# A change to a kernel

A Trainium2 kernel in raw Bass. Each change is traced through the code before it is run; then its result is given, and at the end why.

## The inputs

The reference program's inputs, by name, type and shape:

~~~text
x: float32 [50000, 64]
src: int32 [25000]
dst: int32 [25000]
edge_attr_16: float32 [25000, 16]
edge_attr_3: float32 [25000, 3]
edge_type_8: int32 [25000]
node_type_2: int32 [50000]
L0_gnn_W: float32 [4, 16, 64]
L0_gnn_W_edge: float32 [4, 16, 16]
L0_gnn_a: float32 [4, 48]
L0_gnn_ln_scale: float32 [64]
L0_gnn_ln_bias: float32 [64]
L1_gnn_We1: float32 [129, 64]
L1_gnn_be1: float32 [64]
L1_gnn_We2: float32 [64, 64]
L1_gnn_be2: float32 [64]
L1_gnn_Wa: float32 [64, 1]
L1_gnn_ba: float32 [1]
L1_gnn_Wn1: float32 [128, 64]
L1_gnn_bn1: float32 [64]
L1_gnn_Wn2: float32 [64, 64]
L1_gnn_bn2: float32 [64]
L2_gnn_W_self: float32 [64, 64]
L2_gnn_W_groups: float32 [2, 64, 64]
L3_gnn_W_self: float32 [64, 64]
L3_gnn_b_self: float32 [64]
L3_gnn_W: float32 [8, 64, 64]
L3_gnn_att_src: float32 [8, 64]
L3_gnn_att_dst: float32 [8, 64]
L3_gnn_bias: float32 [8, 64]
~~~

## The kernel

This version passes the check below. Parts that the changes do not touch are left out, as marked.

~~~python
from contextlib import ExitStack
import concourse.bass as bass
from concourse import mybir
F32 = mybir.dt.float32
BF16 = mybir.dt.bfloat16
I32 = mybir.dt.int32
ALU = mybir.AluOpType
ACT = mybir.ActivationFunctionType
AX = mybir.AxisListType
N = 50000
E = 25000
D = 64
P = 125
EJ = E // P
NK = N // P
G = 4
CH = EJ // G
RING = 4
NG = 8
NCH = NK // NG
R = 8
H = 4
HF = 16
LO = 256
HB = 98
# ... lines 26 to 32 left out
        self.sem, self.n = sem, 0
# ... lines 34 to 39 left out
    def __init__(self, sem, per, base=0, g=None):
        self.sem, self.per, self.base, self.n, self.g = sem, per, base, 0, g
# ... lines 42 to 55 left out
    def sem(self, name):
        if name not in self.sems:
            self.sems[name] = self.ctx.enter_context(self.nc.semaphore(name))
        self.raised.append(self.sems[name])
        return self.sems[name]
    def once(self, name):
        return self.ctx.enter_context(self.nc.semaphore(name))
    def passed(self, eng):
        eng.sem_inc(self.sems["waits_passed"], 1)
# ... lines 65 to 67 left out
            def _(sp):
                for s in self.raised:
                    sp.sem_clear(s)
                sp.sem_clear(self.sems["waits_passed"])
        self.raised = []
    def sb(self, name, shape, dt=F32, ctx=None):
        t = (ctx or self.ctx).enter_context(self.nc.sbuf_tensor(name, shape, dt))
        return t
# ... lines 76 to 82 left out
    g.n1p, g.wn1x, g.wn1g, g.wn2p, g.n3p, g.n4p = [g.sb(n, [128, 128]) for n in
                                                   ("n1p", "wn1x", "wn1g", "wn2p", "n3p", "n4p")]
    g.bn1p = g.sb("bn1p", [128, 1])
    g.onesb = g.sb("onesb", [3, P], BF16)
# ... lines 87 to 99 left out
    g.label = g.sb("label", [P, NK])
def load_and_constants(g):
# ... lines 102 to 105 left out
    with ExitStack() as ctx:
        sb = lambda n, s, d=F32: g.sb(n, s, d, ctx)
# ... lines 108 to 127 left out
        with nc.Block() as block:
            @block.sync
            def _(sp):
                def load(dst, src, short=False):
                    L[0] += 16
                    sp.dma_start(dst, src, allow_slow_non_contiguous=short).then_inc(ld, 16)
# ... lines 134 to 175 left out
            def _(pool):
                pool_n.up(pool.memset(g.ones[:, :], 1.0))
                pool_n.up(pool.memset(g.ident[:, :], 0.0))
                pool_n.up(pool.memset(bd[:, :], 1.0))
                pool_n.up(pool.memset(shift[:, :], 0.0))
                pool_n.up(pool.iota(iot[:, :], pattern=[[1, LO]], base=0, channel_multiplier=0))
                pool_n.here(pool)
                pool_n.up(pool.affine_select(out=g.ident[:, :], in_=g.ident[:, :], compare_op=ALU.not_equal,
                                             fill=1.0, base=0, pattern=[[-1, 128]], channel_multiplier=1))
                pool_n.up(pool.affine_select(out=shift[:, :], in_=shift[:, :], compare_op=ALU.not_equal,
                                             fill=1.0, base=D, pattern=[[-1, 128]], channel_multiplier=1))
                pool_n.up(pool.affine_select(out=bd[:, :], in_=bd[:, :], compare_op=ALU.is_ge, fill=0.0, base=0,
                                             pattern=[[-HF, H]], channel_multiplier=1))
                pool_n.here(pool)
                pool_n.up(pool.affine_select(out=bd[:, :], in_=bd[:, :], compare_op=ALU.is_ge, fill=0.0,
                                             base=HF - 1, pattern=[[HF, H]], channel_multiplier=-1))
            steps = {}
            @block.vector
            def _(v):
# ... lines 195 to 296 left out
            def _(t):
                t.wait_ge(pc, PREP)
                t.wait_ge(ld, L[0])
                t.wait_ge(vc, steps["small"])
                t_n.up(t.transpose(ps[:, 0:D], wd[:, :, :].rearrange("p b i -> p (b i)"), g.ident[0:D, 0:D]))
                t_n.up(t.matmul(ps2[:, 0:2 * H], wd[:, :, :].rearrange("p b i -> p (b i)"),
                                abd[:, 0:2, :].rearrange("p k h -> p (k h)"), start=True, stop=True))
                t_n.up(t.matmul(ps3[0:P, 0:D], g.ones[0:D, 0:P], wea[:, :, :].rearrange("p h k -> p (h k)"),
                                start=True, stop=True))
                t.wait_ge(vc, steps["ps_free"])
                t_n.up(t.transpose(ps2[:, 0:D], wg2[:, :, :].rearrange("p g i -> p (g i)"), g.ident[0:D, 0:D]))
                t_n.up(t.transpose(ps[:, 0:D], ws2[:, :, :].rearrange("p b i -> p (b i)"), g.ident[0:D, 0:D]))
                t_n.up(t.matmul(ps3[:, 0:R], shift[:, :], u3[0:D, 0:R], start=True, stop=True))
def histogram(g):
    sem = g.sem
    onehot, used, filled, zeroed = sem("hist_onehot"), sem("hist_used"), sem("hist_filled"), sem("hist_zeros")
    vc, tc = sem("base_vector"), sem("base_tensor")
    with ExitStack() as ctx:
# ... lines 315 to 318 left out
        total = g.sb("row_total", [HB, 2, 2], F32, ctx)
        prev = g.sb("row_prev", [HB, 2, 2], F32, ctx)
        before = g.sb("before", [HB, HB], F32, ctx)
        cnt = [g.ps(f"count{s}", [HB, 512], F32, ctx) for s in range(2)]
        rows = g.ps("rows", [HB, 4], F32, ctx)
        with g.nc.Block() as block:
            @block.vector
            def _(v):
# ... lines 327 to 361 left out
            def _(pool):
                n = Count(g.sem("before_mask"))
                n.up(pool.memset(before[:, :], 1.0))
                n.here(pool)
                n.up(pool.affine_select(out=before[:, :], in_=before[:, :], compare_op=ALU.is_gt, fill=0.0,
                                        base=0, pattern=[[1, HB]], channel_multiplier=-1))
                g.before_sem = n.sem
                n.up(pool.memset(g.strict[:, :], 1.0))
                n.here(pool)
                n.up(pool.affine_select(out=g.strict[:, :], in_=g.strict[:, :], compare_op=ALU.is_gt, fill=0.0,
                                        base=0, pattern=[[1, P]], channel_multiplier=-1))
            @block.tensor
            def _(t):
                t.wait_ge(zeroed, 1)
                for s in range(2):
                    t.matmul(cnt[s][:, :], zero[:, 0:HB], zero[:, :], start=True, stop=False,
                             skip_group_check=True)
# ... lines 379 to 386 left out
                for s in range(2):
                    last = t.matmul(cnt[s][:, :], zero[:, 0:HB], zero[:, :], start=False, stop=True,
                                    skip_group_check=True)
# ... lines 390 to 396 left out
def rank_and_scatter(g):
    sem = g.sem
    two = lambda n: [sem(f"{n}{s}") for s in range(2)]
    onehot, placed, summed, looked = sem("rank_onehot"), sem("rank_placed"), sem("rank_summed"), sem("rank_looked")
    turned, turned_out, same, masked = sem("rank_turned"), sem("rank_turned_out"), sem("rank_same"), sem("rank_masked")
    table_up, table_out = two("table_up"), two("table_out")
    staged, sent = sem("rank_staged"), [g.once(f"rank_sent{b}") for b in range(2)]
    zeroed, cleared = sem("zero_rows_made"), sem("aggregates_cleared")
    RC = 4
    with ExitStack() as ctx:
# ... lines 407 to 422 left out
        with g.nc.Block() as block:
            @block.vector
            def _(v):
# ... lines 426 to 455 left out
            def _(t):
                for s in range(2):
                    t.matmul(tab_ps[s][:, :], g.ident[0:HB, 0:HB], g.base[:, s, :], start=True, stop=False,
                             skip_group_check=True).then_inc(table_up[s], 1)
                t.sem_inc(looked, 1)
                def turn(q, b):
                    for s in range(2):
                        for h in range(2):
                            last = t.transpose(t_ps[b][:, s, h, 0:P], hi[q][:, s, h * HB:(h + 1) * HB], g.identb[0:P, 0:P])
                    last.then_inc(turned, 1)
# ... lines 466 to 498 left out
            def _(a):
                def copy_turned(b):
                    part = t_ps[b][:, :, :, 0:P]
                    a.activation(hitb[b][:, :, :, :], part, ACT.Copy).then_inc(turned_out, 1)
                    a.activation(hit[b][:, :, :, :], part, ACT.Copy).then_inc(turned_out, 1)
                def copy_table(s, b):
                    a.activation(tab[s][b][:, :], tab_ps[s][:, :], ACT.Copy).then_inc(table_out[s], 1)
# ... lines 506 to 508 left out
                a.wait_ge(turned, 1)
                copy_turned(0)
                with a.Fori(0, EJ // RING) as i:
                    for q in range(RING):
                        j, b = i * RING + q, q % 2
                        a.wait_ge(looked, j + 1)
                        a.wait_ge(turned, j + 2)
# ... lines 516 to 520 left out
            def _(pool):
                n = LoopCount(staged, 6, g=g)
                with pool.Fori(0, EJ // (2 * RC)) as i:
                    for b in range(2):
# ... lines 525 to 527 left out
                        pool.wait_ge(sent[b], i * (32 * RC))
# ... lines 529 to 533 left out
                        for s in range(2):
                            for k in range(RC):
                                pool.indirect_dma_start(
# ... lines 537 to 539 left out
                                    bounds_check=E - 1, oob_is_err=False).then_inc(sent[b], 16)
                for b in range(2):
                    pool.wait_ge(sent[b], EJ * 16)
            @block.sync
            def _(sp):
                sp.wait_ge(zeroed, 1)
                for aggr in g.aggr:
                    sp.dma_start(aggr.rearrange("(p a k) d -> p a (k d)", p=P, k=512 // D),
                                 zero[:, :].unsqueeze(1).broadcast_to([P, NK * D // 512, 512])).then_inc(cleared, 16)
                sp.wait_ge(cleared, 16 * len(g.aggr))
def read_orders(g):
    ld, pc, vc = g.sem("orders_loaded"), g.sem("orders_pool"), g.sem("orders_vector")
    with ExitStack() as ctx:
# ... lines 553 to 557 left out
        with g.nc.Block() as block:
            @block.gpsimd
            def _(pool):
                for s in range(2):
                    pool.memset(nxt[s][:, :], -1.0).then_inc(pc, 1)
                    pool.memset(prv[s][:, :], -1.0).then_inc(pc, 1)
            @block.sync
            def _(sp):
                sp.wait_ge(pc, 4)
                for s, f in ((0, DST), (1, SRC)):
                    flat = g.sorted[s].rearrange("(p j) r -> p j r", p=P)
                    sp.dma_start(rec[s][:, :, :], flat).then_inc(ld, 16)
                    sp.dma_start(prv[s][1:P, :], flat[0:P - 1, EJ - 1, f:f + 1],
                                 allow_slow_non_contiguous=True).then_inc(ld, 16)
                    sp.dma_start(nxt[s][0:P - 1, :], flat[1:P, 0, f:f + 1],
                                 allow_slow_non_contiguous=True).then_inc(ld, 16)
            @block.vector
            def _(v):
                n = Count(vc)
                v.wait_ge(ld, 96)
                for s, f in ((0, DST), (1, SRC)):
# ... lines 579 to 587 left out
                    n.up(v.scalar_tensor_tensor(rowf[:, :], same[:, :], SKIP, key, ALU.mult, ALU.add))
                    if s == 0:
                        n.up(v.tensor_copy(g.goes_on[:, :], same[:, :]))
                    n.here(v)
                    n.up(v.tensor_copy(g.out_row[s][:, :], rowf[:, :]))
                    n.up(v.tensor_tensor_scan(g.open[s][:, :], g.cont[s][:, :], g.ones[0:P, 0:1].broadcast_to([P, EJ]),
                                              1.0, ALU.mult, ALU.mult))
                    n.here(v)
                n.up(v.tensor_copy(g.etype[:, :], rec[0][:, :, TYPE]))
                n.up(v.tensor_copy(g.radial[:, :], rec[1][:, :, RADIAL]))
                n.up(v.tensor_copy(g.attn[:, :, :], rec[0][:, :, ATT:ATT + H].rearrange("p j h -> p h j")))
                n.here(v)
def gather(pool, g, rows, table, i, b, c, idx, dst, free, ready, n, sides, width=D):
    pool.wait_ge(free, c + 1)
    g.passed(pool)
    for k in range(sides):
        n.up(pool.tensor_copy(idx[:, k, :], rows[:, k, bass.ds(c * G, G)]))
    n.here(pool, i)
    for t in range(G):
        for k in range(sides):
# ... lines 608 to 621 stand in the diff
    turned, turned_out, made, made_free = sem("turned"), sem("turned_out"), sem("made"), sem("made_free")
    hidden, hidden_out = [sem(f"hidden{k}") for k in range(3)], [sem(f"hidden_out{k}") for k in range(3)]
    diag_ready, msg_ready = sem("diag"), sem("msg")
    with ExitStack() as ctx:
        sb = lambda n, s, d=F32: g.sb(f"{n}_e1", s, d, ctx)
        ps = lambda n, s, d=F32: g.ps(f"{n}_e1", s, d, ctx)
        idx = [sb(f"idx{b}", [P, 2, G], I32) for b in range(2)]
        rows = [sb(f"rows{b}", [P, G, 2 * D]) for b in range(2)]
        xt = [sb(f"xt{b}", [128, G * P]) for b in range(2)]
        first, gate, msg = sb("first", [D, G * P]), sb("gate", [D, G * P]), sb("msg", [D, G * P])
        second = [sb(f"second{b}", [D, G * P]) for b in range(2)]
        diag = [sb(f"diag{b}", [P, G, P]) for b in range(2)]
        tp = [ps(f"tp{b}", [128, G * P]) for b in range(2)]
        h_ps = [ps(f"h{k}", [D, G * P]) for k in range(3)]
        out = [ps(f"out{b}", [P, G, D]) for b in range(2)]
        with g.nc.Block() as block:
            @block.gpsimd
            def _(pool):
                n = LoopCount(copied, 4, g=g)
                with pool.Fori(0, CH // 2) as i:
                    for b in range(2):
                        gather(pool, g, g.ends_of[1], g.feat[1], i, b, i * 2 + b, idx[b], rows[b], turned, row_ready, n, 2)
            @block.tensor
            def _(t):
                t.sem_inc(turned, 2)
                def turn(c, b, has):
                    o = 1 - b
                    if has(0):
                        t.wait_ge(row_ready[b], (c - b) * (16 * G) + 32 * G)
                        for k in range(G):
                            last = t.transpose(tp[b][:, k * P:(k + 1) * P], rows[b][:, k, :], g.ident[0:P, 0:P])
                        last.then_inc(turned, 1)
                    if has(-3):
                        t.wait_ge(msg_ready, c - 2)
                        g.passed(t)
                        if has(-5):
                            t.wait_ge(made_free, c - 4)
                            g.passed(t)
                        for k in range(G):
                            last = t.transpose(out[o][:, k, :], msg[:, k * P:(k + 1) * P], g.ident[0:D, 0:D])
                        last.then_inc(made, 1)
                    if has(-1):
                        t.wait_ge(hidden_out[0], c)
                        g.passed(t)
                        t.matmul(h_ps[1][:, :], g.w2[:, :], first[:, :], start=True, stop=True).then_inc(hidden[1], 1)
                    if has(-2):
                        t.wait_ge(hidden_out[1], c - 1)
                        g.passed(t)
                        t.matmul(h_ps[2][:, :], g.wa[:, :], second[b][:, :], start=True, stop=True).then_inc(hidden[2], 1)
                    if has(0):
                        t.wait_ge(turned_out, c + 1)
                        t.matmul(h_ps[0][:, :], g.w1a[:, :], xt[b][:, :], start=True, stop=False)
                        t.wait_ge(diag_ready, c + 1)
                        t.matmul(h_ps[0][:, :], g.w1r[:, :], diag[b][:, :, :].rearrange("p k e -> p (k e)"),
                                 start=False, stop=True).then_inc(hidden[0], 1)
                turns(t, CH, 6, turn, 0, CH + 2)
            @block.scalar
            def _(a):
                def turn(c, b, has):
                    o = 1 - b
                    if has(0):
                        a.wait_ge(turned, c + 3)
                        if has(-2):
                            a.wait_ge(hidden[0], c - 1)
                        a.activation(xt[b][:, :], tp[b][:, :], ACT.Copy).then_inc(turned_out, 1)
                    if has(-1):
                        a.wait_ge(hidden[1], c)
                        if has(-3):
                            a.wait_ge(msg_ready, c - 2)
                        a.activation(second[o][:, :], h_ps[1][:, :], ACT.Silu, bias=g.be2[:, 0:1]).then_inc(hidden_out[1], 1)
                    if has(-2):
                        a.wait_ge(hidden[2], c - 1)
                        a.activation(gate[:, :], h_ps[2][:, :], ACT.Sigmoid, bias=g.ba[:, 0:1]).then_inc(hidden_out[2], 1)
                    if has(0):
                        a.wait_ge(hidden[0], c + 1)
                        a.activation(first[:, :], h_ps[0][:, :], ACT.Silu, bias=g.be1[:, 0:1]).then_inc(hidden_out[0], 1)
                turns(a, CH, 6, turn, 0, CH + 1)
            @block.vector
            def _(v):
                def turn(c, b, has):
                    o = 1 - b
                    if has(1):
                        if has(-1):
                            v.wait_ge(hidden[0], c)
                        v.tensor_tensor(diag[o][:, :, :], g.ident[0:P, 0:P].unsqueeze(1).broadcast_to([P, G, P]),
                                        g.radial[:, bass.ds((c + 1) * G, G)].unsqueeze(2).broadcast_to([P, G, P]), ALU.mult
                                        ).then_inc(diag_ready, 1)
                    if has(-3):
                        v.wait_ge(made, c - 2)
                        v.tensor_copy(g.val[:, bass.ds((c - 3) * G, G), :], out[o][:, :, :]).then_inc(made_free, 1)
                    if has(-2):
                        v.wait_ge(hidden_out[2], c - 1)
                        v.tensor_tensor(msg[:, :], second[b][:, :], gate[:, :], ALU.mult).then_inc(msg_ready, 1)
                turns(v, CH, 6, turn, -1, CH + 2)
def edges(g, layer):
    if layer == 1:
        return message_edges(g)
    sem = lambda n: g.sem(f"{n}_e")
    row_free, row_ready, copied = sem("rows_free"), [g.once(f"rows_ready{b}_e{layer}") for b in range(2)], sem("idx_copied")
    turned, turned_out, turned_free = sem("turned"), sem("turned_out"), sem("turned_free")
    made, made_free = sem("made"), sem("made_free")
    sides = 1 if layer == 2 else 2
    with ExitStack() as ctx:
        sb = lambda n, s, d=F32: g.sb(f"{n}_e{layer}", s, d, ctx)
        ps = lambda n, s, d=F32: g.ps(f"{n}_e{layer}", s, d, ctx)
        idx = [sb(f"idx{b}", [P, 2, G], I32) for b in range(2)]
        rows = [sb(f"rows{b}", [P, G, 2 * D]) for b in range(2)]
        xt = [sb(f"xt{b}", [128, G * P]) for b in range(2)]
        tp = [ps(f"tp{b}", [128, G * P]) for b in range(2)]
# ... lines 731 to 746 left out
        with g.nc.Block() as block:
            @block.gpsimd
            def _(pool):
                n = LoopCount(copied, 2 * sides, g=g)
                with pool.Fori(0, CH // 2) as i:
                    for b in range(2):
                        gather(pool, g, g.ends_of[0], table, i, b, i * 2 + b, idx[b], rows[b] if layer != 2 else lrow[b],
                               row_free, row_ready, n, sides, D if layer != 2 else g.LW)
            @block.tensor
            def _(t):
# ... lines 757 to 802 left out
            def _(a):
                with a.Fori(0, CH // 2) as i:
                    for b in range(2):
                        c = i * 2 + b
                        a.wait_ge(turned, c + 1)
                        a.wait_ge(turned_free, c + 1)
                        a.activation(xt[b][:, :], tp[b][:, :], ACT.Copy).then_inc(turned_out, 1)
            @block.vector
            def _(v):
# ... lines 812 to 819 left out
                with v.Fori(0, CH // 2) as i:
                    for b in range(2):
                        c = i * 2 + b
                        at = bass.ds(c * G, G)
# ... lines 824 to 865 left out
def carry_on(eng, n, turned, g, k, A, B, C, out, a_sb, row, a_ps, b_ps, c_ps, op0, op1, init, back=False):
# ... lines 867 to 889 left out
def segments(g, layer):
# ... lines 891 to 894 left out
    with ExitStack() as ctx:
        sb = lambda n, s, d=F32: g.sb(f"{n}_m{layer}", s, d, ctx)
# ... lines 897 to 899 left out
        if layer == 0:
# ... lines 901 to 904 left out
            drop, lowered, first = sb("drop", [P, EJ]), sb("lowered", [P, EJ]), sb("first", [P, EJ])
# ... lines 906 to 915 left out
        if layer in (1, 2):
            sizes = [(D, False)]
        with g.nc.Block() as block:
            @block.vector
            def _(v):
# ... lines 921 to 933 left out
                if layer == 0:
# ... lines 935 to 970 left out
                    for h in range(H):
                        part = g.val[:, :, h * HF:(h + 1) * HF]
# ... lines 973 to 1027 left out
                flat = g.val[:, :, :].rearrange("p j f -> p f j")
# ... lines 1029 to 1046 left out
            def _(a):
                if layer == 0:
                    a.wait_ge(vec, g.exp_in)
                    for x in (fac, w, wself):
                        last = a.activation(x[:, :, :], x[:, :, :], ACT.Exp)
                    last.then_inc(sca, 1)
                if layer == 3:
                    a.wait_ge(vec, g.exp_in)
                    for x in (w, es):
                        last = a.activation(x[:, :], x[:, :], ACT.Exp)
                    last.then_inc(sca, 1)
            @block.tensor
            def _(t):
                turn_carries(t, g, vec, ten, sizes, A, B, row, a_ps, b_ps, c_ps)
def scatter(g, layer):
    order = 1 if layer == 1 else 0
    step, staged, sent = g.sem("step_s"), g.sem("staged_s"), [g.once(f"sent{b}_s{layer}") for b in range(2)]
    copied = g.sem("idx_s")
    opn = g.open[order]
    with ExitStack() as ctx:
        stage = [g.sb(f"stage{b}_s{layer}", [P, G, D], F32, ctx) for b in range(2)]
        idx = [g.sb(f"idx{b}_s{layer}", [P, G], I32, ctx) for b in range(2)]
        with g.nc.Block() as block:
            @block.vector
            def _(v):
                n = LoopCount(step, 2 * (3 if layer == 0 else 2))
                with v.Fori(0, CH // 2) as i:
                    for b in range(2):
                        c = i * 2 + b
                        at = bass.ds(c * G, G)
                        v.wait_ge(sent[b], i * (16 * G))
                        if layer == 0:
                            for h in range(H):
                                f = slice(h * HF, (h + 1) * HF)
                                last = v.tensor_tensor(stage[b][:, :, f],
                                                       g.carry[:, f].unsqueeze(1).broadcast_to([P, G, HF]),
                                                       g.reach[:, h, at].unsqueeze(2).broadcast_to([P, G, HF]), ALU.mult)
                            n.up(last)
                        else:
                            n.up(v.tensor_tensor(stage[b][:, :, :], g.carry[:, :].unsqueeze(1).broadcast_to([P, G, D]),
                                                 opn[:, at].unsqueeze(2).broadcast_to([P, G, D]), ALU.mult))
                        n.here(v, i)
                        n.up(v.tensor_tensor(stage[b][:, :, :], stage[b][:, :, :], g.val[:, at, :], ALU.add))
                        n.here(v, i)
                        if layer == 0:
                            for h in range(H):
                                f = slice(h * HF, (h + 1) * HF)
                                last = v.tensor_tensor(stage[b][:, :, f], stage[b][:, :, f],
                                                       g.rz[:, h, at].unsqueeze(2).broadcast_to([P, G, HF]), ALU.mult)
                            n.up(last)
                            n.here(v, i)
                        v.sem_inc(staged, 1)
            @block.gpsimd
            def _(pool):
                n = LoopCount(copied, 2, g=g)
                with pool.Fori(0, CH // 2) as i:
                    for b in range(2):
                        c = i * 2 + b
                        pool.wait_ge(sent[b], i * (16 * G))
                        g.passed(pool)
                        n.up(pool.tensor_copy(idx[b][:, :], g.out_row[order][:, bass.ds(c * G, G)]))
                        n.here(pool, i)
                        pool.wait_ge(staged, c + 1)
                        g.passed(pool)
                        for k in range(G):
                            pool.indirect_dma_start(out=g.aggr[layer],
                                                    out_offset=bass.IndirectOffsetOnAxis(ap=idx[b][:, k:k + 1], axis=0),
                                                    in_=stage[b][:, k, :], in_offset=None,
                                                    bounds_check=N - 1, oob_is_err=False).then_inc(sent[b], 16)
                for b in range(2):
                    pool.wait_ge(sent[b], EJ * 8)
def nodes(g, layer):
# ... lines 1119 to 1125 stand in the diff
    PAIRS = NG // 2
    with ExitStack() as ctx:
# ... lines 1128 to 1136 stand in the diff
        if layer == 1:
            at = two("at", [128, PAIRS * P])
            tpa = [ps(f"tpa{b}", [128, PAIRS * P]) for b in range(2)]
            h_ps = [ps(f"h{b}", [128, PAIRS * P]) for b in range(2)]
            h_sb = two("h_sb", [128, PAIRS * P])
            lab = two("lab", [P, NG, g.LW])
            hidden, hidden_out = sem("hidden"), sem("hidden_out")
            padded = sem("lab_padded")
            lab_done, lab_sent = sem("lab_done"), [sem(f"lab_sent{b}") for b in range(2)]
        dense = {1: g.wn2p, 2: g.n3p, 3: g.n4p}[layer]
        bias = {1: g.bn2c, 3: g.b4c}.get(layer)
# ... lines 1148 to 1284 stand in the diff
    made, relu_done, exp_done, rooted1, rooted2 = sem("made"), sem("summed"), sem("squared"), sem("rooted"), sem("rooted2")
    squared1, squared2, centred1, centred2 = sem("squared1"), sem("squared2"), sem("centred1"), sem("centred2")
    shifted, sent, zeroed = sem("shifted"), [sem(f"sent{b}") for b in range(2)], sem("zeroed")
    elu_steps, norm1_steps, norm2_steps = sem("elu_steps"), sem("norm1_steps"), sem("norm2_steps")
    ELU, SUM1, MEAN1, PER_ELU = 1, 2, 3, 3
    Q1, INV1, SCALE1, ADDED, SUM2, MEAN2, PER_NORM1 = 1, 2, 3, 4, 5, 6, 6
    Q2, INV2, Y, PER_NORM2 = 1, 2, 3, 3
    PAIRS = NG // 2
    with ExitStack() as ctx:
        sb = lambda n, s, d=F32: g.sb(f"{n}_n0", s, d, ctx)
        ps = lambda n, s, d=F32: g.ps(f"{n}_n0", s, d, ctx)
        two = lambda n, s: [sb(f"{n}{b}", s) for b in range(2)]
        rows, arow, y, e, u, cd, sq1, sq2, xb, w, ce = [two(n, [P, NG, D]) for n in (
            "rows", "arow", "y", "e", "u", "cd", "sq1", "sq2", "xb", "w", "ce")]
        xt = two("xt", [128, PAIRS * P])
        mean1, mean2, q1, q2, sd1, sd2, rs1, rs2 = [two(n, [P, NG]) for n in (
            "mean1", "mean2", "q1", "q2", "sd1", "sd2", "rs1", "rs2")]
        eps = sb("eps", [P, 2])
        tp = [ps(f"tp{b}", [128, PAIRS * P]) for b in range(2)]
        out = [ps(f"out{b}", [P, NG, D]) for b in range(2)]
        src, asrc, dst = [table.rearrange("(p k) d -> p k d", p=P) for table in (g.feat[0], g.aggr[0], g.feat[1])]
        wide = lambda x: x[:, :].unsqueeze(2).broadcast_to([P, NG, D])
        flat = lambda x: x[:, :, :].rearrange("p k d -> p (k d)")
        with g.nc.Block() as block:
            @block.sync
            def _(sp):
                def turn(c, b, has):
                    if has(2):
                        if has(0):
                            sp.wait_ge(made, c + 1)
                            g.passed(sp)
                            sp.wait_ge(shifted, c + 1)
                            g.passed(sp)
                        at = bass.ds((c + 2) * NG, NG)
                        sp.dma_start(rows[b][:, :, :], src[:, at, :]).then_inc(row_in[b], 16)
                        sp.dma_start(arow[b][:, :, :], asrc[:, at, :]).then_inc(row_in[b], 16)
                    if has(-2):
                        sp.wait_ge(norm2_steps, (c - 2) * PER_NORM2 + Y)
                        g.passed(sp)
                        sp.dma_start(dst[:, bass.ds((c - 2) * NG, NG), :], y[b][:, :, :]).then_inc(sent[b], 16)
                turns(sp, NCH, 2, turn, -2, NCH + 1)
                for b in range(2):
                    sp.wait_ge(sent[b], NCH * 8)
            @block.tensor
            def _(t):
                def turn(c, b, has):
                    t.wait_ge(row_in[b], (c - b) * 16 + 32)
                    for k in range(PAIRS):
                        last = t.transpose(tp[b][:, k * P:(k + 1) * P],
                                           rows[b][:, 2 * k:2 * k + 2, :].rearrange("p k d -> p (k d)"), g.ident[0:P, 0:P])
                    last.then_inc(turned, 1)
                    if has(-2):
                        t.wait_ge(elu_steps, (c - 2) * PER_ELU + ELU)
                    t.matmul(flat(out[b]), g.ident[0:P, 0:P], flat(arow[b]), start=True, stop=False, skip_group_check=True)
                    t.wait_ge(turned_out, c + 1)
                    for k in range(PAIRS):
                        last = t.matmul(flat(out[b])[:, 2 * D * k:2 * D * (k + 1)], xt[b][:, k * P:(k + 1) * P], g.n1p[:, :],
                                        start=False, stop=True, skip_group_check=True)
                    last.then_inc(made, 1)
                turns(t, NCH, 2, turn, 0, NCH - 1)
            @block.scalar
            def _(a):
                a.activation(eps[:, 0:1], g.ones[0:P, 0:1], ACT.Copy, scale=1e-6).then_inc(zeroed, 1)
                a.activation(eps[:, 1:2], g.ones[0:P, 0:1], ACT.Copy, scale=1e-5).then_inc(zeroed, 1)
                a.wait_ge(zeroed, 2)
                def turn(c, b, has):
                    o = 1 - b
                    if has(-1):
                        a.wait_ge(centred1, c)
                        a.activation(sq1[o][:, :, :], cd[o][:, :, :], ACT.Square).then_inc(squared1, 1)
                    if has(-2):
                        a.wait_ge(centred2, c - 1)
                        a.activation(sq2[b][:, :, :], ce[b][:, :, :], ACT.Square).then_inc(squared2, 1)
                    if has(-1):
                        a.wait_ge(norm1_steps, (c - 1) * PER_NORM1 + Q1)
                        a.activation(sd1[o][:, :], q1[o][:, :], ACT.Sqrt, scale=1.0 / D, bias=eps[:, 0:1]).then_inc(rooted1, 1)
                    if has(-2):
                        a.wait_ge(norm2_steps, (c - 2) * PER_NORM2 + Q2)
                        a.activation(sd2[b][:, :], q2[b][:, :], ACT.Sqrt, scale=1.0 / D, bias=eps[:, 1:2]).then_inc(rooted2, 1)
                    if has(1):
                        a.wait_ge(made, c + 2)
                        a.activation(e[o][:, :, :], out[o][:, :, :], ACT.Relu, scale=-1.0).then_inc(relu_done, 1)
                        a.wait_ge(relu_done, c + 2)
                        a.activation(e[o][:, :, :], e[o][:, :, :], ACT.Exp, scale=-1.0).then_inc(exp_done, 1)
                    if has(2):
                        a.wait_ge(turned, c + 3)
                        a.activation(xt[b][:, :], tp[b][:, :], ACT.Copy).then_inc(turned_out, 1)
                turns(a, NCH, 2, turn, -2, NCH + 1)
            @block.vector
            def _(v):
                def turn(c, b, has):
                    o = 1 - b
                    if has(-1):
                        v.wait_ge(squared1, c)
                        v.tensor_reduce(q1[o][:, :], sq1[o][:, :, :], AX.X, ALU.add).then_inc(norm1_steps, 1)
                    if has(0):
# ... lines 1381 to 1384 left out
                        v.tensor_reduce(mean1[b][:, :], u[b][:, :, :], AX.X, ALU.add).then_inc(elu_steps, 1)
                        v.wait_ge(elu_steps, c * PER_ELU + SUM1)
                        v.tensor_scalar(mean1[b][:, :], mean1[b][:, :], -1.0 / D, None, ALU.mult).then_inc(elu_steps, 1)
                    if has(-2):
                        v.wait_ge(squared2, c - 1)
                        v.tensor_reduce(q2[b][:, :], sq2[b][:, :, :], AX.X, ALU.add).then_inc(norm2_steps, 1)
# ... lines 1391 to 1415 left out
            def _(pool):
                def turn(c, b, has):
                    o = 1 - b
                    if has(0):
                        pool.wait_ge(elu_steps, c * PER_ELU + MEAN1)
                        g.passed(pool)
                        pool.tensor_tensor(cd[b][:, :, :], u[b][:, :, :], wide(mean1[b]), ALU.add).then_inc(centred1, 1)
                    if has(-1):
                        pool.wait_ge(norm1_steps, (c - 1) * PER_NORM1 + MEAN2)
                        g.passed(pool)
                        pool.tensor_tensor(ce[o][:, :, :], w[o][:, :, :], wide(mean2[o]), ALU.add).then_inc(centred2, 1)
                    if has(1):
                        pool.wait_ge(row_in[o], (c + 1 - o) * 16 + 32)
                        g.passed(pool)
                        pool.tensor_tensor(xb[o][:, :, :], rows[o][:, :, :], g.lnw[:, 1, :].unsqueeze(1).broadcast_to([P, NG, D]),
                                           ALU.add).then_inc(shifted, 1)
                turns(pool, NCH, 2, turn, -1, NCH)
def build(nc, args, out, features, aggregates, labelled, sorted_, layers=4):
    with ExitStack() as ctx:
        g = Graph(nc, args, ctx)
        g.feat, g.aggr, g.out, g.labelled, g.sorted = [args["x"]] + features, aggregates, out, labelled, sorted_
# ... lines 1437 to 1459 left out
        for layer in range(layers):
# ... lines 1461 to 1463 left out
def kernel(**inputs):
# ... lines 1465 to 1477 left out
    labelled = nc.dram_tensor("labelled", (N, 72), F32, kind="Internal").ap()
# ... lines 1479 to 1482 left out
~~~

## The check

Each version is built for the chip and then run in the instruction-level simulator with its race detector on. The run must end, and the outputs must be finite and agree with the reference within bounds. A version can fail by a data race, a semaphore race, a deadlock, NaN or inf, wrong values, a read of memory that it has not written, or a refusal by the build. The simulator fills memory that was never written with NaN and refuses most reads of bytes that still belong to an earlier tile. The race detector takes semaphore waits and drains, with what follows from them, as order. Queue order serves between TensorE's matmuls and transposes, except in the row-tile case below; on another engine it does not order a compute instruction's write after an earlier compute instruction's read, whatever the distance. It also counts as data races, when nothing orders them, two engines on one PSUM bank and 32-partition quadrant, reads included; two matmuls from different row tiles of one tiling mode into one bank and quadrant; and two Pool instructions in which different Q7 cores both read or both write the same 16 partitions, the cores being counted from each operand's start partition. A wait on an engine's compute instruction covers its earlier compute instructions. Most reads of SBUF or PSUM bytes last written under another tensor's name are refused, padding included.

## Change 1, to the kernel above

~~~diff
--- before.py
+++ after.py
@@ -608,14 +608,15 @@
             pool.indirect_dma_start(out=dst[:, t, k * width:(k + 1) * width], out_offset=None, in_=table,
                                     in_offset=bass.IndirectOffsetOnAxis(ap=idx[:, k, t:t + 1], axis=0),
                                     bounds_check=N - 1, oob_is_err=False).then_inc(ready[b], 16)
-def turns(eng, total, ahead, turn, first, last):
+def turns(eng, total, ahead, turn, first, last, ring=2):
     for c in range(first, ahead):
-        turn(c, c % 2, lambda k, c=c: 0 <= c + k < total)
-    with eng.Fori(0, (total - 2 * ahead) // 2) as i:
-        for b in range(2):
-            turn(i * 2 + (b + ahead), b, lambda k: True)
+        turn(c, c % ring, lambda k, c=c: 0 <= c + k < total)
+    assert (total - 2 * ahead) % ring == 0
+    with eng.Fori(0, (total - 2 * ahead) // ring) as i:
+        for b in range(ring):
+            turn(i * ring + (b + ahead), (b + ahead) % ring, lambda k: True)
     for c in range(total - ahead, last + 1):
-        turn(c, c % 2, lambda k, c=c: 0 <= c + k < total)
+        turn(c, c % ring, lambda k, c=c: 0 <= c + k < total)
 def message_edges(g):
     sem = lambda n: g.sem(f"{n}_e")
     row_ready, copied = [g.once(f"rows_ready{b}_e1") for b in range(2)], sem("idx_copied")
@@ -1119,7 +1120,8 @@
     if layer == 0:
         return first_nodes(g)
     sem = lambda n: g.sem(f"{n}_n")
-    row_in, row_free, turned, turned_out = [sem(f"in{b}") for b in range(2)], sem("free"), sem("turned"), sem("turned_out")
+    lag = 2 if layer == 1 else 1
+    row_in, turned, turned_out = [sem(f"in{q}") for q in range(4)], sem("turned"), sem("turned_out")
     made, summed, squared, reduced, rooted = sem("made"), sem("summed"), sem("squared"), sem("reduced"), sem("rooted")
     inverse, y_done, sent = sem("inverse"), sem("y_done"), [sem(f"sent{b}") for b in range(2)]
     zeroed = sem("zeroed")
@@ -1128,9 +1130,10 @@
         sb = lambda n, s, d=F32: g.sb(f"{n}_n{layer}", s, d, ctx)
         ps = lambda n, s, d=F32: g.ps(f"{n}_n{layer}", s, d, ctx)
         two = lambda n, s: [sb(f"{n}{b}", s) for b in range(2)]
-        rows, arow, y, v_sb = [two(n, [P, NG, D]) for n in ("rows", "arow", "y", "v")]
+        rows, arow = [[sb(f"{n}{q}", [P, NG, D]) for q in range(4)] for n in ("rows", "arow")]
+        y, v_sb = [two(n, [P, NG, D]) for n in ("y", "v")]
         xt = two("xt", [128, PAIRS * P])
-        sq, q, sd, rs = two("sq", [P, NG, D]), two("q", [P, NG]), two("sd", [P, NG]), two("rs", [P, NG])
+        sq, q_sb, sd, rs = two("sq", [P, NG, D]), two("q", [P, NG]), two("sd", [P, NG]), two("rs", [P, NG])
         eps = sb("eps", [P, 1])
         out = [ps(f"out{b}", [P, NG, D]) for b in range(2)]
         tp = [ps(f"tp{b}", [128, PAIRS * P]) for b in range(2)]
@@ -1148,137 +1151,128 @@
         by_part = lambda table: table.rearrange("(p k) d -> p k d", p=P)
         src, asrc, labelled = by_part(g.feat[layer]), by_part(g.aggr[layer]), by_part(g.labelled)
         dst = by_part(g.feat[layer + 1] if layer < 3 else g.out)
+        all_turns = lambda eng, turn, first, last: turns(eng, NCH, 5, turn, first, last, ring=4)
         with g.nc.Block() as block:
             @block.sync
             def _(sp):
-                def load(c, b):
-                    sp.dma_start(rows[b][:, :, :], src[:, bass.ds(c * NG, NG), :]).then_inc(row_in[b], 16)
-                    sp.dma_start(arow[b][:, :, :], asrc[:, bass.ds(c * NG, NG), :]).then_inc(row_in[b], 16)
-                def store(c, b):
-                    sp.dma_start(dst[:, bass.ds(c * NG, NG), :], y[b][:, :, :]).then_inc(sent[b], 16)
-                    if layer == 1:
-                        sp.wait_ge(lab_done, c * 2 + 6)
+                def turn(c, q, has):
+                    if has(2):
+                        at, into = bass.ds((c + 2) * NG, NG), (q + 2) % 4
+                        if has(-2):
+                            sp.wait_ge(summed, c - 1)
+                            g.passed(sp)
+                        sp.dma_start(rows[into][:, :, :], src[:, at, :]).then_inc(row_in[into], 16)
+                        sp.dma_start(arow[into][:, :, :], asrc[:, at, :]).then_inc(row_in[into], 16)
+                    if has(-lag - 2):
+                        j, b = c - (lag + 2), (q - lag) % 2
+                        at = bass.ds(j * NG, NG)
+                        sp.wait_ge(y_done, j + 1)
                         g.passed(sp)
-                        sp.dma_start(labelled[:, bass.ds(c * NG, NG), :], lab[b][:, :, :]).then_inc(lab_sent[b], 16)
-                for b in range(2):
-                    load(b, b)
-                with sp.Fori(0, NCH // 2 - 1) as i:
-                    for b in range(2):
-                        sp.wait_ge(row_free, i * 2 + b + 1)
-                        g.passed(sp)
-                        load(i * 2 + (2 + b), b)
-                    for b in range(2):
-                        sp.wait_ge(y_done, i * 2 + b + 1)
-                        g.passed(sp)
-                        store(i * 2 + b, b)
-                for b in range(2):
-                    sp.wait_ge(y_done, NCH - 1 + b)
-                    store(NCH - 2 + b, b)
+                        sp.dma_start(dst[:, at, :], y[b][:, :, :]).then_inc(sent[b], 16)
+                        if layer == 1:
+                            sp.wait_ge(lab_done, j * 2 + 2)
+                            g.passed(sp)
+                            sp.dma_start(labelled[:, at, :], lab[b][:, :, :]).then_inc(lab_sent[b], 16)
+                all_turns(sp, turn, -2, NCH + lag + 1)
                 for b in range(2):
                     sp.wait_ge(sent[b], NCH * 8)
                     if layer == 1:
                         sp.wait_ge(lab_sent[b], NCH * 8)
             @block.tensor
             def _(t):
-                with t.Fori(0, NCH // 2) as i:
-                    for b in range(2):
-                        c = i * 2 + b
-                        t.wait_ge(row_in[b], i * 32 + 32)
+                def turn(c, q, has):
+                    b, o = q % 2, (q + 1) % 2
+                    if has(0):
+                        t.wait_ge(row_in[q], (c - q) * 8 + 32)
                         for side, to in ((rows, tp), (arow, tpa)) if layer == 1 else ((rows, tp),):
                             for k in range(PAIRS):
                                 last = t.transpose(to[b][:, k * P:(k + 1) * P],
-                                                   side[b][:, 2 * k:2 * k + 2, :].rearrange("p k d -> p (k d)"),
+                                                   side[q][:, 2 * k:2 * k + 2, :].rearrange("p k d -> p (k d)"),
                                                    g.ident[0:P, 0:P])
                             last.then_inc(turned, 1)
-                    if layer == 1:
-                        for b in range(2):
-                            c = i * 2 + b
-                            t.wait_ge(turned_out, c * 2 + 2)
-                            t.matmul(h_ps[b][:, :], g.wn1x[:, :], xt[b][:, :], start=True, stop=False)
-                            t.matmul(h_ps[b][:, :], g.wn1g[:, :], at[b][:, :], start=False, stop=True).then_inc(hidden, 1)
-                    for b in range(2):
-                        c = i * 2 + b
-                        if layer == 1:
-                            t.wait_ge(hidden_out, c + 1)
-                        else:
-                            t.wait_ge(turned_out, c + 1)
-                        t.wait_ge(summed, c + 1)
-                        flat = out[b][:, :, :].rearrange("p k d -> p (k d)")
+                    if layer == 1 and has(-1):
+                        t.wait_ge(turned_out, c * 2)
+                        t.matmul(h_ps[o][:, :], g.wn1x[:, :], xt[o][:, :], start=True, stop=False)
+                        t.matmul(h_ps[o][:, :], g.wn1g[:, :], at[o][:, :], start=False, stop=True).then_inc(hidden, 1)
+                    if has(-lag):
+                        kb = (q - lag) % 2
+                        t.wait_ge(hidden_out if layer == 1 else turned_out, c - (lag - 1))
+                        if has(-lag - 2):
+                            t.wait_ge(summed, c - (lag + 1))
+                        flat = out[kb][:, :, :].rearrange("p k d -> p (k d)")
                         if bias is not None:
-                            t.matmul(flat, g.onesb[:, :], bias[:, :, :].rearrange("p k d -> p (k d)"), start=True, stop=False, skip_group_check=True)
-                        lhs = h_sb[b] if layer == 1 else xt[b]
+                            t.matmul(flat, g.onesb[:, :], bias[:, :, :].rearrange("p k d -> p (k d)"), start=True,
+                                     stop=False, skip_group_check=True)
+                        lhs = h_sb[kb] if layer == 1 else xt[kb]
                         for k in range(PAIRS):
                             last = t.matmul(flat[:, 2 * D * k:2 * D * (k + 1)], lhs[:, k * P:(k + 1) * P], dense[:, :],
                                             start=bias is None, stop=True, skip_group_check=True)
                         last.then_inc(made, 1)
+                all_turns(t, turn, 0, NCH - 1 + lag)
             @block.scalar
             def _(a):
                 a.activation(eps[:, :], g.ones[0:P, 0:1], ACT.Copy, scale=1e-5).then_inc(zeroed, 1)
                 a.wait_ge(zeroed, 1)
-                with a.Fori(0, NCH // 2) as i:
-                    for b in range(2):
-                        c = i * 2 + b
-                        a.wait_ge(made, c + 1)
-                        if layer == 1:
-                            a.wait_ge(turned, c * 2 + 1)
-                            a.activation(xt[b][:, :], tp[b][:, :], ACT.Copy).then_inc(turned_out, 1)
-                            a.wait_ge(turned, c * 2 + 2)
-                            a.activation(at[b][:, :], tpa[b][:, :], ACT.Copy).then_inc(turned_out, 1)
-                        else:
-                            a.wait_ge(turned, c + 1)
-                            a.activation(xt[b][:, :], tp[b][:, :], ACT.Copy).then_inc(turned_out, 1)
-                    if layer == 1:
-                        for b in range(2):
-                            a.wait_ge(hidden, i * 2 + b + 1)
-                            a.activation(h_sb[b][:, :], h_ps[b][:, :], ACT.Silu, bias=g.bn1p[:, 0:1]).then_inc(hidden_out, 1)
-                    for b in range(2):
-                        a.wait_ge(summed, i * 2 + b + 3)
-                        a.activation(sq[b][:, :, :], v_sb[b][:, :, :], ACT.Square).then_inc(squared, 1)
-                    for b in range(2):
-                        a.wait_ge(reduced, i * 2 + b + 1)
-                        a.activation(sd[b][:, :], q[b][:, :], ACT.Sqrt, scale=1.0 / D, bias=eps[:, 0:1]).then_inc(rooted, 1)
+                def turn(c, q, has):
+                    b, o, jb = q % 2, (q + 1) % 2, (q - lag - 1) % 2
+                    if has(0):
+                        if has(-2):
+                            a.wait_ge(hidden if layer == 1 else made, c - 1)
+                        for k, (to, part) in enumerate(((xt, tp), (at, tpa)) if layer == 1 else ((xt, tp),)):
+                            a.wait_ge(turned, c * lag + (k + 1))
+                            a.activation(to[b][:, :], part[b][:, :], ACT.Copy).then_inc(turned_out, 1)
+                    if has(-lag - 1):
+                        a.wait_ge(summed, c - lag)
+                        a.activation(sq[jb][:, :, :], v_sb[jb][:, :, :], ACT.Square).then_inc(squared, 1)
+                        a.wait_ge(reduced, c - lag)
+                        a.activation(sd[jb][:, :], q_sb[jb][:, :], ACT.Sqrt, scale=1.0 / D, bias=eps[:, 0:1]).then_inc(rooted, 1)
+                    if layer == 1 and has(-1):
+                        a.wait_ge(hidden, c)
+                        if has(-3):
+                            a.wait_ge(made, c - 2)
+                        a.activation(h_sb[o][:, :], h_ps[o][:, :], ACT.Silu, bias=g.bn1p[:, 0:1]).then_inc(hidden_out, 1)
+                all_turns(a, turn, 0, NCH + lag)
             @block.vector
             def _(v):
-                v.sem_inc(summed, 2)
-                if layer == 1:
-                    v.sem_inc(lab_done, 4)
-                v.sem_inc(made, 2)
-                with v.Fori(0, NCH // 2) as i:
-                    for b in range(2):
-                        c = i * 2 + b
-                        v.wait_ge(made, c + 3)
-                        v.tensor_tensor(v_sb[b][:, :, :], out[b][:, :, :], (rows if layer == 1 else arow)[b][:, :, :],
+                def turn(c, q, has):
+                    kq, kb, jb = (q - lag) % 4, (q - lag) % 2, (q - lag - 1) % 2
+                    if has(-lag - 1):
+                        v.wait_ge(squared, c - lag)
+                        v.tensor_reduce(q_sb[jb][:, :], sq[jb][:, :, :], AX.X, ALU.add).then_inc(reduced, 1)
+                    if has(-lag):
+                        v.wait_ge(made, c - (lag - 1))
+                        if has(-lag - 2):
+                            v.wait_ge(y_done, c - (lag + 1))
+                        v.tensor_tensor(v_sb[kb][:, :, :], out[kb][:, :, :], (rows if layer == 1 else arow)[kq][:, :, :],
                                         ALU.add).then_inc(summed, 1)
-                        v.wait_ge(summed, c + 3)
-                        v.sem_inc(row_free, 1)
-                    for b in range(2):
-                        v.wait_ge(squared, i * 2 + b + 1)
-                        v.tensor_reduce(q[b][:, :], sq[b][:, :, :], AX.X, ALU.add).then_inc(reduced, 1)
-                    for b in range(2):
-                        c = i * 2 + b
-                        v.wait_ge(rooted, c + 1)
-                        v.reciprocal(rs[b][:, :], sd[b][:, :]).then_inc(inverse, 1)
-                        v.wait_ge(inverse, c + 1)
-                        v.wait_ge(sent[b], i * 16)
-                        if layer == 1:
-                            v.wait_ge(lab_done, i * 4 + (2 * b + 1))
-                        scale = rs[b][:, :].unsqueeze(2).broadcast_to([P, NG, D])
-                        v.tensor_tensor(y[b][:, :, :], v_sb[b][:, :, :], scale, ALU.mult).then_inc(y_done, 1)
-            @block.gpsimd
-            def _(pool):
-                if layer == 1:
+                    if has(-lag - 1):
+                        v.wait_ge(rooted, c - lag)
+                        v.reciprocal(rs[jb][:, :], sd[jb][:, :]).then_inc(inverse, 1)
+                        v.wait_ge(inverse, c - lag)
+                        if has(-lag - 3):
+                            v.wait_ge(sent[jb], (c - (lag + 1 + jb)) * 8)
+                            if layer == 1:
+                                v.wait_ge(lab_done, (c - (lag + 2)) * 2 - 1)
+                        v.tensor_tensor(y[jb][:, :, :], v_sb[jb][:, :, :],
+                                        rs[jb][:, :].unsqueeze(2).broadcast_to([P, NG, D]), ALU.mult).then_inc(y_done, 1)
+                all_turns(v, turn, 0, NCH + lag)
+            if layer == 1:
+                @block.gpsimd
+                def _(pool):
                     for b in range(2):
                         pool.memset(lab[b][:, :, D:], 0.0).then_inc(padded, 1)
                     pool.wait_ge(padded, 2)
-                    with pool.Fori(0, NCH // 2) as i:
-                        for b in range(2):
-                            c = i * 2 + b
-                            pool.wait_ge(lab_sent[b], i * 16)
-                            pool.wait_ge(y_done, c + 1)
+                    def turn(j, q, has):
+                        b = q % 2
+                        if has(-2):
+                            pool.wait_ge(lab_sent[b], (j - b) * 8)
                             g.passed(pool)
-                            pool.tensor_copy(lab[b][:, :, 0:D], y[b][:, :, :]).then_inc(lab_done, 1)
-                            pool.tensor_copy(lab[b][:, :, D:D + 1], g.label[:, bass.ds(c * NG, NG)].unsqueeze(2)
-                                             ).then_inc(lab_done, 1)
+                        pool.wait_ge(y_done, j + 1)
+                        g.passed(pool)
+                        pool.tensor_copy(lab[b][:, :, 0:D], y[b][:, :, :]).then_inc(lab_done, 1)
+                        pool.tensor_copy(lab[b][:, :, D:D + 1], g.label[:, bass.ds(j * NG, NG)].unsqueeze(2)
+                                         ).then_inc(lab_done, 1)
+                    all_turns(pool, turn, 0, NCH - 1)
 def first_nodes(g):
     sem = lambda n: g.sem(f"{n}_n")
     row_in, turned, turned_out = [sem(f"in{b}") for b in range(2)], sem("turned"), sem("turned_out")
~~~

### Trace

1. The hunks in order.
- `turns` gains `ring`; slot is `c % ring`, in the loop `(b + ahead) % ring`; an assert is added.
- `row_in` becomes four semaphores, `row_free` goes, `lag` is 2 for layer 1, else 1.
- `rows`, `arow` become four buffers each; `q` becomes `q_sb`.
- All five engines of `nodes` become `turn` functions under `all_turns` (ahead 5, ring 4); the opening `sem_inc` of `summed`, `lab_done`, `made` go.

2. Constants. NK = 400, NCH = 50. `(50 - 10) % 4 == 0`; the loop runs 10 trips, c = 5..44, slot (b+5)%4 = c%4. Old callers: ahead 6 with CH = 50 gives 38 % 2 = 0; ahead 2 gives 46 % 2 = 0; even ahead leaves slot b unchanged. Inside the loop `has` is always true. Offsets used run from -lag-3 = -5 to +2: 5-5 = 0 and 44+2 = 46 < 50, so that is sound. `-2 % 4` = 2, so the turn c = -2 has `into` = 0.

3. Space. SBUF grows by four tiles of 8·64·4 = 2 KiB per partition; the resident total is in left-out lines and cannot be formed. PSUM allocations are unchanged.

4. `row_in`. Chunk c lands in slot c%4, two DMAs of 16. The wait is `(c - q) * 8 + 32`: c=0 gives 32, c=4 gives 64, c=49 (q=1) gives 416 = 13·32. Each value is the full count of both DMAs; the next load into that slot waits for `summed`, which follows the tensor wait. No ambiguity.

5. Reloading slot `into` for chunk c+2 overwrites chunk c-2. `sp.wait_ge(summed, c - 1)` means the add of chunk c-2 is done. That add waited for `made` of chunk c-2, which covers TensorE's earlier transposes of `rows` and `arow`. Both readers are covered. The add's own read of `arow[kq]` follows `made`, and so `row_in`.

6. `tp[b]`, `tpa[b]`: transposes of chunk c overwrite what ScalarE copied for c-2, with no direct wait. Layer 1: turn c-1 waited `turned_out >= 2(c-1)`, both copies of chunks 0..c-2. For c=2, turn 1 waits 2. Other layers: turn c-1 waited `turned_out >= c-1`, chunk c-2. Covered. The copies wait `c * lag + (k + 1)`: 2c+1, 2c+2 for layer 1, c+1 otherwise, matching the increments.

7. `xt[b]`, `at[b]` rewrite for chunk c: `hidden` (or `made`) >= c-1 is the matmul of chunk c-2, its last reader. Reads: layer 1 turn c handles chunk c-1, needs 2c, waits `c * 2`; others wait `turned_out >= c`.

8. `h_ps[o]`: turn c writes chunk c-1 over chunk c-3, read by Silu. Turn c-1 waited `hidden_out >= c-2`, which is Silu of chunk c-3; for c=3, turn 2 has has(-2) and waits 1. Silu waits `hidden >= c`. Its write of `h_sb[o]` waits `made >= c-2`, chunk c-3. The dense matmul of chunk c-2 waits `hidden_out >= c-1`. All match.

9. `out[kb]`, chunk k = c-lag: overwrite waits `summed >= c-lag-1` = k-1, the add of chunk k-2. The add waits `made >= k+1`. With `bias` None each `start=True` matmul clears the bank's bits but not data (the Trainium skill, PSUM), and nothing accumulates afterwards, so values stand. ScalarE never touches `out`.

10. `v_sb[kb]` write of chunk k: `y_done >= k-1` is the multiply of chunk k-2, closing the same-engine write after read. Square of k-2 also read it; that multiply followed `rooted` of k-2, covering Square. Square of j = c-lag-1 waits `summed >= j+1`. The multiply's read of `v_sb[jb]` follows `rooted`, hence `summed`.

11. Small tiles, chunk j against j-2.
- `sq`: ScalarE waited `reduced >= j` at chunk j-1, covering reduce j-2.
- `q_sb`: the reduce waits `squared >= j+1`; a wait on that Square covers the earlier Sqrt of j-2.
- `sd`: Sqrt j waits `reduced >= j+1`, covering the earlier reciprocal j-2.
- `rs`: is the multiply of j-2 ordered before reciprocal j? At turn c the add is chunk j+1 and waits `y_done >= j`, which covers multiply j-2. In the last turn (j=49) has(-lag) is false and that wait is absent; the previous turn's add of chunk 49 waited `y_done >= 48`, multiply 47. That closes it.

12. `y[jb]`. `sent[jb] >= (j - jb) * 8`: j=2 gives 16, j=49 gives 384 = 24 stores (chunks 1..47). The next increment of that semaphore waits for `y_done` of j, so the wait is unambiguous. `lab_done >= (j-1)*2 - 1` = 2j-3: chunk m's first copy is increment 2m+1, so m = j-2 gives 2j-3; j=2 gives 1. The old code, less its 4 pre-increments, waited the same odd count (c=2: 5-4 = 1). Both Pool copies span the same partitions from 0, each core on its own 16, so the first increment belongs to the `y` copy.

13. Stores. j = c-lag-2, slot `(q - lag) % 2` = j%2. `y_done >= j+1`; `lab_done >= 2j+2` covers both copies. The last turn c = 51+lag gives j = 49; final waits 400 = 25·16. Pool rewrites `lab[b]` after `lab_sent[b] >= (j - b) * 8`: j=2 gives 16. The padding memset is waited through `padded`.

14. Deadlock, layer 1, written as engine(turn).
- T(c) needs S(c-2) load, A(c-1) copies and Silu, V(c-2) add.
- A(c) needs T(c), T(c-1), V(c-1) add, V(c) reduce.
- V(c) reduce needs A(c) Square, which needs A(c) copy after T(c) transposes. The add needs T(c) `made`, which needs only turn c-1 of A. The reciprocal needs A(c) Sqrt, after the reduce. The multiply of j = c-3 needs the store of chunk c-5, S(c-1), and Pool c-5.
- S(c) needs the add of chunk c-2, V(c); then `y_done` of c-4, V(c-1).
S(c-1) needs V(c-1) only; T(c) needs V(c-2). No cycle. For lag 1: S(c) needs V(c-1) twice; V(c)'s multiply of c-2 needs the store of c-4, S(c-1). Also acyclic. Last turns: TensorE ends with chunk 49's `made`, ScalarE and VectorE at c = 50+lag give j = 49.

15. Expressions. Waits are loop value times or plus constants, forms the kernel already builds (`(c - b) * (16 * G) + 32 * G`); `c * lag` with lag 1 is a plain product. Layers 1 to 3 each use one more semaphore net (two added, one removed). `g.passed` raises `waits_passed`, which `sp.sem_clear(self.sems["waits_passed"])` clears; no printed line waits for its total. Without a Pool block, layers 2 and 3 lose no instruction.

16. No fault follows from the printed lines. The riskiest accesses are the `tp` overwrite, closed by the previous turn's `t.wait_ge(turned_out, c * 2)`, and the final `rs` write, closed by `v.wait_ge(y_done, c - (lag + 1))` one turn earlier. SBUF growth of 8 KiB remains unsummed. A pass is forecast.

Verdict before the run: it passes the check (chance of passing: 82 in 100).

### Result

The version passed the check.

## Why change 1 passed

A near version failed with a data race:

~~~text
RaceCondition: Single-core race (core 0)
WRITE(v0_n1) without proper synchronization with prior op READ(v0_n1) which is DVE instruction #4898, but this WRITE is only synchronized with DVE instructions through #4897.
Prior Instruction I-4476 : DVE TensorTensor wait:S[inverse_n]>=1 out=[dt.float32@y0_n1_set:[[512, 125], [1, 512]]] in=[dt.float32@v0_n1_set:[[512, 125], [1, 512]], dt.float32@rs0_n1_set:[[8, 125], [1, 8], [0, 64]]] op=AluOpType.mult  update:S[y_done_n]++1
[cut]
~~~

From that version to this one:

~~~diff
--- before.py
+++ after.py
@@ -1242,4 +1242,6 @@
                     if has(-lag):
                         v.wait_ge(made, c - (lag - 1))
+                        if has(-lag - 2):
+                            v.wait_ge(y_done, c - (lag + 1))
                         v.tensor_tensor(v_sb[kb][:, :, :], out[kb][:, :, :], (rows if layer == 1 else arow)[kq][:, :, :],
                                         ALU.add).then_inc(summed, 1)
~~~

The tightest place is the rewrite of `v_sb[kb]`. The add for chunk k = c-lag overwrites the slot that the multiply for chunk k-2 read at the end of the previous VectorE turn. By the check's stated rule, queue order on VectorE does not order a write after an earlier read, while a wait on an instruction covers its earlier ones. `v.wait_ge(y_done, c - (lag + 1))` supplies the order: k-1 is that multiply's count.

The near version lacks it. I-4476 reads `v0_n1`, waits `inverse_n>=1` and raises `y_done_n`: the multiply of chunk 0, turn 3. The writer is cut from the message; it is likely the add of chunk 2, turn 4, which now waits `y_done >= 1`. That write was synchronized only through #4897, likely the reciprocal just before the multiply; the waits on `squared` and `made` do not reach #4898.

Before the change, `v.wait_ge(inverse, c + 1)` of slot 1 covered slot 0's multiply, and `v.wait_ge(summed, c + 3)` of slot 0 covered slot 1's. The new interleaving removed that cover.

The Trainium skill, VectorE: DVE Perf Modes, measures a same-engine read after write as unsafe but does not cover this write after read; the chip was not run.

The trace in hindsight. Step 10 decided it, naming the wait and the hazard that the near run shows. Step 14 is false in "S(c-1) needs V(c-1) only": in layer 1 it also waits `lab_done >= j * 2 + 2` from Pool for chunk c-5, which needs V(c-2) and S(c-3); still no cycle. Step 16 ranked the `rs` write as riskiest, though `v.wait_ge(inverse, c - lag)` one turn earlier already covers it; the `y_done` wait is needed for `v_sb`. Steps 3 and 15 rested on left-out lines; the pass settles space, and in the simulator `waits_passed`. Step 12's order of Pool completions was inferred and stays open for the chip.

To carry over. When a raw Bass loop is re-pipelined so that stages of different chunks interleave on VectorE, check each double-buffered tile that this engine both reads and rewrites for a semaphore wait that covers the earlier read. Waits that covered it by their position in the old order may no longer lie between the two.
